# A change to a kernel

A Trainium2 kernel in raw Bass. Each change is traced through the code before it is run; then its result is given, and at the end why.

## The inputs

From the reference program:

~~~python
kernel_name = 'mk_conv_preact_d2_conv_nchw256_r4_c5e8cd'
~~~

The reference program's inputs, by name, type and shape:

~~~text
x: float32 [32, 64, 28, 28]
L0_conv_w1: float32 [256, 64, 3, 3]
L0_conv_bn1_scale: float32 [256]
L0_conv_bn1_bias: float32 [256]
L0_conv_bn1_mean: float32 [256]
L0_conv_bn1_var: float32 [256]
L0_conv_w2: float32 [256, 64, 3, 3]
L0_conv_bn2_scale: float32 [256]
L0_conv_bn2_bias: float32 [256]
L0_conv_bn2_mean: float32 [256]
L0_conv_bn2_var: float32 [256]
L0_conv_lambdas: float32 [4]
L1_conv_masks: float32 [8, 128, 128]
L1_conv_conv_w: float32 [1, 3, 7, 7]
L1_conv_in_gamma: float32 [64]
L1_conv_in_beta: float32 [64]
~~~

## The kernel

This version passes the check below. Parts that the changes do not touch are left out, as marked.

~~~python
from contextlib import ExitStack
import numpy as np
import concourse.bass as bass
from concourse import mybir
ALU = mybir.AluOpType
ACT = mybir.ActivationFunctionType
AX_X = mybir.AxisListType.X
F32 = mybir.dt.float32
BF16 = mybir.dt.bfloat16
F16 = mybir.dt.float16
P = 128
B, C, H, W = 32, 64, 28, 28
HW = H * W
HALF = HW // 2
RH = H // 2
NT = B // 2
G = 4
PW = W + 2
PAD = (H + 2) * PW
PADX = PAD + 32
KS = 5
CH = 4
CP = CH * W
NJ = H // CH
MB, MH, MW = 8, 128, 128
KW = 7
NCH = 3
EPS = 1e-5
ROUND = 1.5 * 2.0 ** 23
SHIFT = 2.0 ** 11
SELECTED = 5.0
K_ID = 0
K_MEAN = K_ID + P
K_PAIR = K_MEAN + 2
K_FOLD = K_PAIR + P
K_SEL = K_FOLD + P
K_RH = K_SEL + 64
K_RW = K_RH + H
K_SCALE = K_RW + CH * CP
K_N = K_SCALE + 1
Q_SCALE, Q_BIAS, Q_MEAN, Q_VAR, Q_LAM, Q_GAMMA, Q_BETA, Q_N = 0, 4, 8, 12, 16, 18, 19, 20
LAST_SKEW = 9
STEPS = NT + LAST_SKEW + 1
class Pair:
    def __init__(self, h, off):
        self.known = isinstance(h, int)
        self.t = h * 2 + off if off else h * 2
        self.half = h + off // 2 if off // 2 else h
        self.par = off % 2
    def runs(self):
        return not self.known or 0 <= self.t < NT
def wait(eng, sem, count):
    if isinstance(count, int) and count <= 0:
        return
    eng.wait_ge(sem, count)
UNITS = ["c1_0", "c1_1", "y", "c1_2", "c1_3", "c2_0", "c2_1"]
SKEW = {"c1": 2, "y": 4, "c2": 3}
def unit_slot(par, name):
    return (len(UNITS) * par + UNITS.index(name)) % 3
def unit_before(step_known, k, par, name):
# ... lines 61 to 71 left out
        if step_known and not 0 <= k - back - SKEW[other.split("_")[0]] < NT:
            continue
        return back, other
def run_steps(eng, first_loop, step):
    for k in range(first_loop):
        step(k // 2, k % 2)
    with eng.Fori(first_loop // 2, NT // 2) as h:
        step(h, 0)
        step(h, 1)
    for k in range(NT, STEPS):
        step(k // 2, k % 2)
def build(nc, x, w1, w2, par, masks, att_w, cst, sel, out):
    x_v = x.rearrange("(t i) c h w -> t (i c) (h w)", i=2)
    out_v = out.rearrange("(t i) c h w -> t (i c) (h w)", i=2)
    m_dram = nc.dram_tensor("mask_rows", (B, HW), F32, kind="Internal").ap()
    a_dram = nc.dram_tensor("attention_rows", (B, HW), F32, kind="Internal").ap()
# ... lines 88 to 90 left out
    with ctx:
        def sb(name, shape, dt):
            return ctx.enter_context(nc.sbuf_tensor(name, shape, dt))
        def sem(name):
            return ctx.enter_context(nc.semaphore(name))
        X = sb("X", [P, NT, HW], F32)
        U = sb("U", [P, 2, PADX], BF16)
        R = sb("R", [P, 2, 2, 2, PAD], BF16)
        relu = sb("relu", [P, 2, HW], BF16)
        S2 = sb("S2", [P, 2, 2, 2, PAD], BF16)
        RD = sb("RD", [P, 2, 2, 2, HW], F16)
        acc0 = sb("acc0", [P, 2, HW], F32)
# ... lines 103 to 135 left out
        cs = sb("cs", [P, K_N], F32)
# ... lines 137 to 143 left out
        shf = sb("shf", [P, 4], F32)
# ... lines 145 to 152 left out
        mfull = sb("mfull", [MH, MB, MW], F32)
        mh = sb("mh", [MW, MB, H], F32)
        mhw = sb("mhw", [CP, MB + 2, NJ], F32)
        mlo = sb("mlo", [CP, MB, NJ], F32)
        mT = sb("mT", [CP, B, NJ], F32)
        mR = sb("mR", [CP, 2, CP], F32)
        w1f = o[:, :, :].rearrange("p a n -> p (a n)")[:, 0:KS * 2 * P]
        w2f = fin[:, :, :].rearrange("p a n -> p (a n)")[:, 0:2 * 9 * 64]
        big = [ctx.enter_context(nc.psum_tensor(f"big{i}", [P, 2, 512], F32)) for i in range(3)]
        small = [ctx.enter_context(nc.psum_tensor(f"small{i}", [P, 512], F32)) for i in range(2)]
# ... lines 163 to 165 left out
        w1_signs, w2_signs, w2_ready = sem("w1_signs"), sem("w2_signs"), sem("w2_ready")
        cleared, prep, prep_pow, bn1_ready = sem("cleared"), sem("prep"), sem("prep_pow"), sem("bn1_ready")
        mix_ready, beta_ready, beta_sum = sem("mix_ready"), sem("beta_ready"), sem("beta_sum")
        mask_h, mask_hs, mask_hw, mask_mix, mask_turned, mask_rows = (
            sem(n) for n in ("mask_h", "mask_hs", "mask_hw", "mask_mix", "mask_turned", "mask_rows"))
# ... lines 171 to 177 left out
        var1, var2, var3 = sem("var1"), sem("var2"), sem("var3")
# ... lines 179 to 183 left out
        conv1_done, relu_done, gated = sem("conv1_done"), sem("relu_done"), sem("gated")
# ... lines 185 to 187 left out
        u_ready, diag_ready, turned, maxed, pooled = (
            sem(n) for n in ("u_ready", "diag_ready", "turned", "maxed", "pooled"))
# ... lines 190 to 206 left out
        def _(sp):
            def load_x(a):
                if not a.runs():
                    return
                waits_apart(sp, a, (x_in[a.par], a.half * 16))
                sp.dma_start(X[:, a.t, :], x_v[a.t]).then_inc(x_in[a.par], 16)
# ... lines 213 to 230 left out
            def load_mask_rows(a):
                if a.par == 0 or not a.runs():
                    return
                waits_apart(sp, a, (att_masked, a.half))
                sp.dma_start(mask_r[:, :], m_group[a.half])\
                  .then_inc(mask_r_in, 16)
            def store_attention(a):
                if a.par == 0 or not a.runs():
                    return
                waits_apart(sp, a, (att_masked, a.half + 1))
                sp.dma_start(a_group[a.half], att_m[:, :]).then_inc(att_stored, 16)
            def load_attention(a):
                if not a.runs():
                    return
                waits_apart(sp, a, (att_stored, (a.half + 1) * 16), (o_ready, a.t - 1))
                for i in range(2):
                    sp.dma_start(att_b[64 * i:64 * i + 64, a.par, :],
                                 a_dram[a.t * 2 + i].partition_broadcast(64)).then_inc(att_bc[a.par], 16)
            def store_out(a):
                if not a.runs():
                    return
                waits_apart(sp, a, (fin_added, a.t + 1))
                sp.dma_start(out_v[a.t], fin[:, a.par, :]).then_inc(stored[a.par], 16)
            def step(h, j):
                if not (isinstance(h, int) and h == 0):
                    load_x(Pair(h, j))
                if Pair(h, j - 8).par == 0:
                    load_attention(Pair(h, j - 8))
                    load_attention(Pair(h, j - 7))
                load_mask(Pair(h, j - 3))
                load_mask_rows(Pair(h, j - 6))
                store_out(Pair(h, j - 10))
                spread_signs(Pair(h, j - 1))
                store_attention(Pair(h, j - 6))
            sp.dma_start(w1f, w1).then_inc(w1_in, 16)
            load_x(Pair(0, 0))
            sp.dma_start(cs[:, :], cst).then_inc(cst_in, 16)
            load_x(Pair(0, 1))
            sp.dma_start(w2f, w2).then_inc(w2_in, 16)
            for k in range(3):
                step(k // 2, k % 2)
            for g in range(2):
                sp.wait_ge(mask_rows, g + 1)
                sp.dma_start(m_dram.rearrange("(g b) (j n) -> g (b j) n", g=2, n=CP)[g], mR[:, g, :])\
                  .then_inc(mask_stored, 16)
            sp.wait_ge(mask_stored, 32)
            for k in range(3, 12):
                step(k // 2, k % 2)
            with sp.Fori(12 // 2, NT // 2) as h:
                step(h, 0)
                step(h, 1)
            for k in range(NT, STEPS + 1):
                step(k // 2, k % 2)
            for i in range(2):
                sp.wait_ge(stored[i], NT // 2 * 16)
        @block.gpsimd
        def _(pool):
            pool.memset(mhalf[:, :], -0.5).then_inc(half_ready, 1)
            pool.memset(U[:, :, :], 0.0).then_inc(cleared, 1)
            pool.memset(S2[:, :, :, :, :], 0.0).then_inc(cleared, 1)
            pool.memset(red[:, :, :, :], 0.0).then_inc(cleared, 1)
            pool.wait_ge(half_ready, 1)
# ... lines 293 to 296 left out
            def power1(a):
                if a.runs():
                    pool.wait_ge(var1, a.t + 1)
                    wait(pool, acc0_ready, a.t - 1)
                    pool.tensor_tensor(r1[:, a.par:a.par + 1], ve1[:, a.par:a.par + 1], mhalf[:, 0:1],
                                       ALU.pow).then_inc(rstd1, 1)
# ... lines 303 to 314 left out
            def mask_column(a):
                if not a.runs():
                    return
                wait(pool, mask_mix, 8)
                wait(pool, att_done, a.half)
                pool.tensor_copy(red[:, 2, 1:NJ + 1, 2 * a.par:2 * a.par + 2].rearrange("p j b -> p b j"),
                                 mT[:, bass.ds(a.t * 2, 2), :])\
                    .then_inc(mask_col, 1)
            def mask_attention(a):
                if a.par == 0 or not a.runs():
                    return
                pool.wait_ge(sigm, a.half + 1)
                pool.wait_ge(mask_r_in, (a.half + 1) * 16)
                wait(pool, att_stored, a.half * 16)
                pool.tensor_tensor(att_m[:, :], att_s[:, :], mask_r[:, :], ALU.mult).then_inc(att_masked, 1)
            def power3(a):
                if a.runs():
                    pool.wait_ge(var3, a.t + 1)
                    wait(pool, affine3, a.t - 1)
                    pool.tensor_tensor(r3[:, a.par:a.par + 1], ve3[:, a.par:a.par + 1], mhalf[:, 0:1],
                                       ALU.pow).then_inc(rstd3, 1)
            def last_sum(a):
                if a.runs():
                    pool.wait_ge(fin_relu, a.t + 1)
                    pool.tensor_tensor(fin[:, a.par, :], fin[:, a.par, :], X[:, a.t, :], ALU.add)\
                        .then_inc(fin_added, 1)
            def step(h, j):
                mask_attention(Pair(h, j - 6))
                power1(Pair(h, j - 1))
                last_sum(Pair(h, j - 10))
                mask_column(Pair(h, j - 5))
                power3(Pair(h, j - 9))
                power2(Pair(h, j - 4))
            for k in range(12):
                step(k // 2, k % 2)
            with pool.Fori(12 // 2, NT // 2) as h:
                step(h, 0)
                step(h, 1)
            for k in range(NT, STEPS + 1):
                step(k // 2, k % 2)
        @block.scalar
        def _(act):
            act.dma_start(prm[:, :], par).then_inc(par_in, 16)
            act.dma_start(mfull[:, :, :], masks.rearrange("b h w -> h b w")).then_inc(mask_in, 16)
            act.dma_start(selz[:, :, :], sel).then_inc(att_in, 16)
            act.dma_start(atw[:, :], att_w).then_inc(att_in, 16)
            act.wait_ge(w1_in, 16)
            act.activation(w1s[:, :, :].rearrange("p k o -> p (k o)"), w1f, ACT.Sign).then_inc(w1_signs, 1)
            def sign_x(a):
                if not a.runs():
                    return
                wait(act, cleared, 1)
                act.wait_ge(mean1, a.t + 1)
                wait(act, spread[a.par], a.half * 64)
                act.activation(U[:, a.par, PW + 1:PW + 1 + H * PW].rearrange("p (h w) -> p h w", w=PW)[:, :, 0:W],
                               X[:, a.t, :].rearrange("p (h w) -> p h w", w=W), ACT.Sign,
                               bias=nm1[:, a.par:a.par + 1]).then_inc(signed, 1)
            def relu_unit(a, n):
                if not a.runs():
                    return
                act.wait_ge(conv1_done, a.t * 4 + n + 1)
                wait(act, gated, a.t * 4 + (n - 1) if n != 1 else a.t * 4)
                q = n % 2
                act.activation(relu[:, n % 2, :].rearrange("p (a n) -> p a n", a=2),
                               big[unit_slot((a.par + SKEW["c1"]) % 2, f"c1_{n}")][:, :, 0:HALF], ACT.Relu,
                               bias=shf[:, q:q + 1], scale=inv[:, q:q + 1]).then_inc(relu_done, 1)
            def start_sum(a):
                if not a.runs():
                    return
                act.wait_ge(bias1, a.t + 1)
                wait(act, y_added, a.t - 1)
                act.activation(acc0[:, a.par, :], X[:, a.t, :], ACT.Identity, bias=b1[:, a.par:a.par + 1],
                               scale=r1[:, a.par:a.par + 1]).then_inc(acc0_ready, 1)
            def sigmoid(a):
                if a.par == 0 or not a.runs():
                    return
                act.wait_ge(att_done, a.half + 1)
                wait(act, att_masked, a.half)
                act.activation(att_s[:, :], small[1][0:4 * NJ, 0:CP], ACT.Sigmoid).then_inc(sigm, 1)
            def last_relu(a):
                if not a.runs():
                    return
                act.wait_ge(affine3, a.t + 1)
                wait(act, stored[a.par], a.half * 16)
                act.activation(fin[:, a.par, :], o[:, a.par, :], ACT.Relu, bias=bi3[:, a.par:a.par + 1],
                               scale=sc3[:, a.par:a.par + 1]).then_inc(fin_relu, 1)
            def step(h, j):
                sigmoid(Pair(h, j - 6))
                relu_unit(Pair(h, j - 2), 0)
                sign_x(Pair(h, j - 1))
                relu_unit(Pair(h, j - 2), 1)
                start_sum(Pair(h, j - 3))
                relu_unit(Pair(h, j - 2), 2)
                relu_unit(Pair(h, j - 2), 3)
                last_relu(Pair(h, j - 9))
            for k in range(2):
                step(0, k)
            act.wait_ge(w2_in, 16)
            act.activation(w2s[:, :, :, :].rearrange("p q t o -> p (q t o)"), w2f, ACT.Sign).then_inc(w2_signs, 1)
            act.wait_ge(bn1_ready, 1)
            for k in range(2, 12):
                step(k // 2, k % 2)
            with act.Fori(12 // 2, NT // 2) as h:
                step(h, 0)
                step(h, 1)
            for k in range(NT, STEPS):
                step(k // 2, k % 2)
        @block.vector
        def _(dve):
# ... lines 424 to 428 left out
            def stats_x(a):
                if not a.runs():
                    return
                waits_apart(dve, a, (x_in[a.par], (a.half + 1) * 16), (local1, a.t), (group1, a.t - 1),
                            (var1, a.t - 1))
                stats_of(a, 0, X[:, a.t, :], stats1, local1, mv1)
# ... lines 435 to 443 left out
            def terms1(a):
                if not a.runs():
                    return
                wait(dve, signed, a.t - 1)
                wait(dve, rstd1, a.t - 1)
                wait(dve, bias1, a.t - 1)
                wait(dve, var1, a.t)
                group_terms(a, mv1, nm1[:, a.par:a.par + 1], small[1], group1, mean1, steps1, ve1, var1)
            def make_bias1(a):
                if not a.runs():
                    return
                dve.wait_ge(rstd1, a.t + 1)
                if a.known and a.t == 0:
                    dve.wait_ge(beta_ready, 1)
                wait(dve, acc0_ready, a.t - 1)
                dve.scalar_tensor_tensor(b1[:, a.par:a.par + 1], nm1[:, a.par:a.par + 1],
                                         r1[:, a.par:a.par + 1], beta[:, :], ALU.mult, ALU.add)\
                   .then_inc(bias1, 1)
            def gate(a, n):
                if not a.runs():
                    return
                dve.wait_ge(relu_done, a.t * 4 + n + 1)
                wait(dve, conv2_done, a.t * 2 - 2)
                i, q = n // 2, n % 2
                dst = S2[:, a.par, i, q, PW + 1:PW + 1 + (H - 1) * PW + W]
                dst = bass.AP(dst.tensor, dst.offset, [list(dst.ap[0]), [PW, H], [1, W]])
                dve.tensor_scalar(dst, relu[:, n % 2, :].rearrange("p (h w) -> p h w", w=W), 0.0, None,
                                  ALU.is_gt).then_inc(gated, 1)
            def split_sums(a, i):
                if not a.runs():
                    return
                dve.wait_ge(conv2_done, a.t * 2 + i + 1)
                wait(dve, y_done, a.t - 1)
                v = big[unit_slot((a.par + SKEW["c2"]) % 2, f"c2_{i}")][:, :, 0:HALF]
                whole = RD[:, a.par, i, 0, :].rearrange("p (a n) -> p a n", a=2)
                dve.tensor_scalar(whole, v, ROUND, ROUND, ALU.add, ALU.subtract).then_inc(rounded, 1)
                dve.wait_ge(rounded, a.t * 2 + i + 1)
                dve.tensor_tensor(RD[:, a.par, i, 1, :].rearrange("p (a n) -> p a n", a=2), whole, v,
                                  ALU.subtract).then_inc(split, 1)
# ... lines 483 to 497 left out
            def terms2(a):
                if not a.runs():
                    return
                wait(dve, var2, a.t)
                wait(dve, rstd2, a.t - 1)
                group_terms(a, mv2, nm2[:, bass.ds(a.t, 1)], small[0], group2, mean2, steps2, ve2, var2)
            def make_u(a):
                if not a.runs():
                    return
                dve.wait_ge(mask_bc[a.par], (a.half + 1) * 32)
                wait(dve, turned, a.t * 3 - 3)
                dve.scalar_tensor_tensor(u[:, a.par, :], X[:, a.t, :], nm2[:, bass.ds(a.t, 1)],
                                         mask_b[:, a.par, :], ALU.add, ALU.mult).then_inc(u_ready, 1)
            def reduce_chunks(a, n):
                if not a.runs():
                    return
                dve.wait_ge(turned, a.t * 3 + n + 1)
                wait(dve, att_done, a.half)
                j0, nj = 3 * n, min(3, NJ - 3 * n)
                ps = small[n % 2][0:CP, 0:nj * (P + 2)].rearrange("p (j m) -> p j m", m=P + 2)
                dst = [red[:, c, 1 + j0:1 + j0 + nj, 2 * a.par:2 * a.par + 2] for c in range(2)]
                dve.tensor_reduce(dst[1], ps[:, :, 0:P].rearrange("p j (i c) -> p j i c", i=2), AX_X, ALU.max)\
                   .then_inc(maxed, 1)
                dve.tensor_copy(dst[0], ps[:, :, P:P + 2]).then_inc(pooled, 1)
            def attend(a):
                if not a.runs():
                    return
# ... lines 525 to 536 left out
            def affine(a):
                if not a.runs():
                    return
                dve.wait_ge(rstd3, a.t + 1)
                dve.tensor_scalar(sc3[:, a.par:a.par + 1], r3[:, a.par:a.par + 1], r2[:, bass.ds(a.t, 1)],
                                  g5[:, 0:1], ALU.mult, ALU.mult).then_inc(steps3, 1)
                dve.wait_ge(steps3, a.t * 3 + 3)
                dve.scalar_tensor_tensor(bi3[:, a.par:a.par + 1], mv3[:, a.par, 0:1], sc3[:, a.par:a.par + 1],
                                         g5[:, 1:2], ALU.mult, ALU.subtract, reverse1=True)\
                   .then_inc(affine3, 1)
            def step(h, j):
                gate(Pair(h, j - 2), 0)
                split_sums(Pair(h, j - 4), 1)
                terms1(Pair(h, j - 1))
                make_bias1(Pair(h, j - 2))
                gate(Pair(h, j - 2), 1)
                finish_block(Pair(h, j - 4))
                reduce_chunks(Pair(h, j - 5), 0)
                gate(Pair(h, j - 2), 2)
                reduce_chunks(Pair(h, j - 5), 1)
                gate(Pair(h, j - 2), 3)
                reduce_chunks(Pair(h, j - 5), 2)
                stats_x(Pair(h, j))
                attend(Pair(h, j - 9))
                split_sums(Pair(h, j - 3), 0)
                terms2(Pair(h, j - 4))
                affine(Pair(h, j - 9))
                make_u(Pair(h, j - 4))
            n_prep = [0]
            def link(ins):
                n_prep[0] += 1
                ins.then_inc(prep, 1)
                dve.wait_ge(prep, n_prep[0])
            def scales():
# ... lines 571 to 574 left out
                link(dve.tensor_tensor(tmp[:, :], prm[:, Q_MEAN:Q_MEAN + 4], inv[:, :], ALU.mult))
                dve.tensor_tensor(shf[:, :], prm[:, Q_BIAS:Q_BIAS + 4], tmp[:, :], ALU.subtract)\
                   .then_inc(bn1_ready, 1)
                dve.wait_ge(bn1_ready, 1)
                link(dve.tensor_tensor(kap[:, :], shf[:, 2:4], prm[:, Q_LAM:Q_LAM + 2], ALU.mult))
                dve.tensor_tensor(kaps[:, :], kap[:, 0:1], kap[:, 1:2], ALU.add).then_inc(beta_sum, 1)
                link(dve.tensor_tensor(alpha[:, 0:1], inv[:, 3:4], prm[:, Q_LAM + 1:Q_LAM + 2], ALU.mult))
# ... lines 582 to 589 left out
            def mix_weights():
# ... lines 591 to 595 left out
                dve.wait_ge(beta_sum, 2)
                dve.tensor_copy(beta[:, :], small[0][:, 0:1]).then_inc(beta_ready, 1)
            def scale_w2():
                dve.wait_ge(w2_signs, 1)
                dve.tensor_scalar(w2t[:, :, :, :].rearrange("p q t o -> p (q t o)"),
                                  w2s[:, :, :, :].rearrange("p q t o -> p (q t o)"),
                                  cs[:, K_SCALE:K_SCALE + 1], None, ALU.mult).then_inc(w2_ready, 1)
            def mask_work():
                dve.wait_ge(mask_h, 1)
                dve.tensor_copy(mh[:, :, :].rearrange("p b h -> p (b h)"), big[2][:, 0, 0:MB * H])\
                   .then_inc(mask_hs, 1)
                dve.wait_ge(mask_hw, 1)
                ps = big[2][0:CP, 1, 0:MB * NJ].rearrange("p (b j) -> p b j", j=NJ)
                dve.tensor_copy(mhw[:, 1:MB + 1, :], ps).then_inc(mask_hs, 1)
                dve.tensor_copy(mhw[:, 0, :], ps[:, 0, :]).then_inc(mask_hs, 1)
                dve.tensor_copy(mhw[:, MB + 1, :], ps[:, MB - 1, :]).then_inc(mask_hs, 1)
                dve.wait_ge(mask_hs, 4)
                n_r = B // MB
                m_v = mT[:, :, :].rearrange("p (b r) j -> p b r j", r=n_r)
# ... lines 615 to 621 left out
                    dve.scalar_tensor_tensor(m_v[:, :, r, :], mhw[:, lo + 1:lo + 1 + MB, :], hi_w, mlo[:, :, :],
                                             ALU.mult, ALU.add).then_inc(mask_mix, 1)
                    dve.wait_ge(mask_mix, 2 * r + 2)
                for g in range(2):
                    dve.wait_ge(mask_turned, g + 1)
                    dve.tensor_copy(mR[:, g, :], big[2][0:CP, g, 0:CP]).then_inc(mask_rows, 1)
            def band_work():
                dve.wait_ge(band_made, 1)
                n = NCH * 3 * CH
                for i in range(2):
                    dve.tensor_copy(band[:, :, RH * i:RH * (i + 1)],
                                    big[1][0:CP, i, 0:RH * n].rearrange("p (w c) -> p c w", c=n))\
                       .then_inc(band_ready, 1)
            step(0, 0)
            scales()
            step(0, 1)
            dve.wait_ge(cleared, 3)
            mix_weights()
            scale_w2()
            mask_work()
            band_work()
            for k in range(2, 12):
                step(k // 2, k % 2)
            with dve.Fori(12 // 2, NT // 2) as h:
                step(h, 0)
                step(h, 1)
            for k in range(NT, STEPS):
                step(k // 2, k % 2)
        @block.tensor
        def _(pe):
            def group_stats(a, mv, local, ps, group):
                pe.wait_ge(local, a.t + 1)
                pe.matmul(ps[:, 0:2], cs[:, K_PAIR:K_PAIR + P], mv[:, a.par, :], start=True, stop=True)\
                  .then_inc(group, 1)
            def after_sigmoid(h, off):
                b = Pair(h, off if off % 2 else off - 1)
                if b.runs():
                    pe.wait_ge(sigm, b.half + 1)
            def stats_x(a):
                if not a.runs():
                    return
                b = Pair(a.h, a.off - 5)
                if b.runs():
                    pe.wait_ge(pooled, b.t * 3 + 2)
                after_sigmoid(a.h, a.off - 5)
                wait(pe, var1, a.t)
                group_stats(a, mv1, local1, small[1], group1)
            def stats_x1(a):
                if not a.runs():
                    return
                b = Pair(a.h, a.off - 1)
                if b.runs():
                    pe.wait_ge(pooled, b.t * 3 + 3)
                group_stats(a, mv2, local2, small[0], group2)
            def free_big(name, h, j):
                known = isinstance(h, int)
# ... lines 678 to 692 left out
            def conv1(h, j, n):
# ... lines 694 to 701 left out
                for hh in range(2):
                    for s, (copy, dy, dx) in enumerate(taps):
                        mm = pe.matmul(acc[:, hh, 0:HALF], w1s[:, s, q * P:(q + 1) * P],
                                       window(RH * hh, dy, dx, R[:, a.par, i, copy, :]),
                                       start=(s == 0), stop=(s == KS - 1))
                mm.then_inc(conv1_done, 1)
            def conv2(h, j, i):
                a = Pair(h, j - SKEW["c2"])
                if not a.runs():
                    return
                free_big(f"c2_{i}", h, j)
                pe.wait_ge(gated, a.t * 4 + 2 * i + 2)
                acc = big[unit_slot(j, f"c2_{i}")]
                for hh in range(2):
                    for t in range(9):
                        for q in range(2):
                            mm = pe.matmul(acc[64 * q:64 * q + 64, hh, 0:HALF], w2t[:, q, t, :],
                                           window(RH * hh, t // 3, t % 3, S2[:, a.par, i, q, :]),
                                           start=(t == 0), stop=(t == 8))
                mm.then_inc(conv2_done, 1)
            def mix(h, j):
                a = Pair(h, j - SKEW["y"])
# ... lines 724 to 728 left out
                for hh in range(2):
                    for m in range(6):
                        for i in range(2):
                            mm = pe.matmul(acc[64 * i:64 * i + 64, hh, 0:HALF], wa[:, m // 3, m % 3, :],
                                           RD[:, a.par, i, m // 3, HALF * hh:HALF * (hh + 1)],
                                           start=(m == 0), stop=(m == 5))
                mm.then_inc(y_done, 1)
            def turn(a, n):
                if not a.runs():
                    return
                if n == 0:
                    pe.wait_ge(u_ready, a.t + 1)
                    pe.wait_ge(diag_ready, a.t + 1)
                elif n == 1:
                    after_sigmoid(a.h, a.off - 1)
                    b = Pair(a.h, a.off + 4)
                    if b.runs():
                        pe.wait_ge(var1, b.t + 1)
                else:
                    pe.wait_ge(pooled, a.t * 3 + 1)
                for j in range(3 * n, min(3 * n + 3, NJ)):
                    at = (j - 3 * n) * (P + 2)
                    mm = pe.matmul(small[n % 2][0:CP, at:at + P + 2], u[:, a.par, CP * j:CP * (j + 1)],
                                   diag[:, a.par, :], start=True, stop=True)
                mm.then_inc(turned, 1)
            def attention(a):
                if a.par == 0 or not a.runs():
                    return
                pe.wait_ge(pooled, a.t * 3 + 3)
                pe.wait_ge(mask_col, a.t + 1)
                b = Pair(a.h, a.off + 4)
                if b.runs():
                    pe.wait_ge(var1, b.t + 1)
                for m in range(9):
                    c, dj = m // 3, m % 3
                    mm = pe.matmul(small[1][0:4 * NJ, 0:CP], red[:, c, dj:dj + NJ, :].rearrange("p j b -> p (j b)"),
                                   band[:, m * CH:(m + 1) * CH, :].rearrange("p k w -> p (k w)"),
                                   start=(m == 0), stop=(m == 8))
                mm.then_inc(att_done, 1)
            def step(h, j):
                def at(skew):
                    a = Pair(h, j - skew)
                    a.h, a.off = h, j - skew
                    return a
                attention(at(6))
                conv1(h, j, 0)
                stats_x(at(1))
                conv1(h, j, 1)
                mix(h, j)
                turn(at(5), 0)
                conv1(h, j, 2)
                turn(at(5), 1)
                conv1(h, j, 3)
                turn(at(5), 2)
                conv2(h, j, 0)
                stats_x1(at(4))
                conv2(h, j, 1)
            def resize_mask():
                pe.wait_ge(mask_in, 16)
                for b in range(MB):
                    mm = pe.matmul(big[2][:, 0, b * H:(b + 1) * H], mfull[:, b, :], cs[:, K_RH:K_RH + H],
                                   start=True, stop=True)
                mm.then_inc(mask_h, 1)
            def resize_mask_w():
                pe.wait_ge(mask_hs, 1)
                for k in range(CH):
                    mm = pe.matmul(big[2][0:CP, 1, 0:MB * NJ], cs[:, K_RW + CP * k:K_RW + CP * (k + 1)],
                                   mh[:, :, k:H:CH], start=(k == 0), stop=(k == CH - 1))
                mm.then_inc(mask_hw, 1)
            def band_matrices():
                pe.wait_ge(att_in, 32)
                n = NCH * 3 * CH
                for w in range(W):
                    mm = pe.matmul(big[1][0:CP, w // RH, (w % RH) * n:(w % RH + 1) * n],
                                   selz[:, w, :], atw[:, :], start=True, stop=True)
                mm.then_inc(band_made, 1)
            def turn_mask():
                pe.wait_ge(mask_mix, 8)
                for g in range(2):
                    pe.matmul(big[2][0:CP, g, 0:CP], mT[:, 16 * g:16 * g + 16, :].rearrange("p b j -> p (b j)"),
                              cs[0:CP, K_ID:K_ID + CP], start=True, stop=True).then_inc(mask_turned, 1)
            pe.wait_ge(cst_in, 16)
            step(0, 0)
            step(0, 1)
            resize_mask()
            pe.wait_ge(beta_sum, 1)
            pe.matmul(small[0][:, 0:1], cs[:, K_FOLD:K_FOLD + P], kaps[:, :], start=True, stop=True)\
              .then_inc(beta_sum, 1)
            resize_mask_w()
            band_matrices()
            turn_mask()
            pe.wait_ge(mask_rows, 2)
            pe.wait_ge(band_ready, 2)
            pe.wait_ge(beta_ready, 1)
            pe.wait_ge(w1_signs, 1)
            step(1, 0)
            pe.wait_ge(w2_ready, 1)
            pe.wait_ge(mix_ready, 6)
            for k in range(3, 10):
                step(k // 2, k % 2)
            with pe.Fori(10 // 2, NT // 2) as h:
                step(h, 0)
                step(h, 1)
            for k in range(NT, STEPS):
# ... lines 833 to 837 left out
    at = (np.arange(n_out, dtype=f) + f(0.5)) * inv - f(0.5)
# ... lines 839 to 858 left out
def kernel(x, L0_conv_w1, L0_conv_bn1_scale, L0_conv_bn1_bias, L0_conv_bn1_mean, L0_conv_bn1_var, L0_conv_w2,
# ... lines 860 to 872 left out
    for at, one, two in ((Q_SCALE, L0_conv_bn1_scale, L0_conv_bn2_scale), (Q_BIAS, L0_conv_bn1_bias, L0_conv_bn2_bias),
                         (Q_MEAN, L0_conv_bn1_mean, L0_conv_bn2_mean), (Q_VAR, L0_conv_bn1_var, L0_conv_bn2_var)):
# ... lines 875 to 877 left out
    prm[:, Q_GAMMA] = np.tile(np.asarray(L1_conv_in_gamma), 2)
    prm[:, Q_BETA] = np.tile(np.asarray(L1_conv_in_beta), 2)
# ... lines 880 to 893 left out
    args = {n: nc.dram_tensor(f"in_{n}", a.shape, mybir.dt.from_np(a.dtype), kind="ExternalInput").ap()
            for n, a in arrays.items()}
    out = nc.dram_tensor("out", (B, C, H, W), F32, kind="ExternalOutput").ap()
# ... lines 897 to 900 left out
~~~

## The check

Each version is built for the chip and then run in the instruction-level simulator with its race detector on. The run must end, and the outputs must be finite and agree with the reference within bounds. A version can fail by a data race, a semaphore race, a deadlock, NaN or inf, wrong values, a read of memory that it has not written, or a refusal by the build. The simulator fills memory that was never written with NaN and refuses most reads of bytes that still belong to an earlier tile. The race detector takes semaphore waits and drains, with what follows from them, as order. Queue order serves between TensorE's matmuls and transposes, except in the row-tile case below; on another engine it does not order a compute instruction's write after an earlier compute instruction's read, whatever the distance. It also counts as data races, when nothing orders them, two engines on one PSUM bank and 32-partition quadrant, reads included; two matmuls from different row tiles of one tiling mode into one bank and quadrant; and two Pool instructions in which different Q7 cores both read or both write the same 16 partitions, the cores being counted from each operand's start partition. A wait on an engine's compute instruction covers its earlier compute instructions. Most reads of SBUF or PSUM bytes last written under another tensor's name are refused, padding included.

## Change 1, to the kernel above

~~~diff
--- before.py
+++ after.py
@@ -39,8 +39,9 @@
 K_SCALE = K_RW + CH * CP
 K_N = K_SCALE + 1
 Q_SCALE, Q_BIAS, Q_MEAN, Q_VAR, Q_LAM, Q_GAMMA, Q_BETA, Q_N = 0, 4, 8, 12, 16, 18, 19, 20
-LAST_SKEW = 9
-STEPS = NT + LAST_SKEW + 1
+LAST_SKEW = 7
+STEPS = NT + LAST_SKEW
+FIRST_LOOP = 8
 class Pair:
     def __init__(self, h, off):
         self.known = isinstance(h, int)
@@ -53,8 +54,8 @@
     if isinstance(count, int) and count <= 0:
         return
     eng.wait_ge(sem, count)
-UNITS = ["c1_0", "c1_1", "y", "c1_2", "c1_3", "c2_0", "c2_1"]
-SKEW = {"c1": 2, "y": 4, "c2": 3}
+UNITS = ["c1_0", "c1_1", "c2_0", "y", "c1_2", "c1_3", "c2_1"]
+SKEW = {"c1": 1, "y": 3, "c2": 2}
 def unit_slot(par, name):
     return (len(UNITS) * par + UNITS.index(name)) % 3
 def unit_before(step_known, k, par, name):
@@ -72,14 +73,6 @@
         if step_known and not 0 <= k - back - SKEW[other.split("_")[0]] < NT:
             continue
         return back, other
-def run_steps(eng, first_loop, step):
-    for k in range(first_loop):
-        step(k // 2, k % 2)
-    with eng.Fori(first_loop // 2, NT // 2) as h:
-        step(h, 0)
-        step(h, 1)
-    for k in range(NT, STEPS):
-        step(k // 2, k % 2)
 def build(nc, x, w1, w2, par, masks, att_w, cst, sel, out):
     x_v = x.rearrange("(t i) c h w -> t (i c) (h w)", i=2)
     out_v = out.rearrange("(t i) c h w -> t (i c) (h w)", i=2)
@@ -96,7 +89,7 @@
         X = sb("X", [P, NT, HW], F32)
         U = sb("U", [P, 2, PADX], BF16)
         R = sb("R", [P, 2, 2, 2, PAD], BF16)
-        relu = sb("relu", [P, 2, HW], BF16)
+        relu = sb("relu", [P, G, HW], BF16)
         S2 = sb("S2", [P, 2, 2, 2, PAD], BF16)
         RD = sb("RD", [P, 2, 2, 2, HW], F16)
         acc0 = sb("acc0", [P, 2, HW], F32)
@@ -252,34 +245,33 @@
                 waits_apart(sp, a, (fin_added, a.t + 1))
                 sp.dma_start(out_v[a.t], fin[:, a.par, :]).then_inc(stored[a.par], 16)
             def step(h, j):
-                if not (isinstance(h, int) and h == 0):
-                    load_x(Pair(h, j))
-                if Pair(h, j - 8).par == 0:
-                    load_attention(Pair(h, j - 8))
-                    load_attention(Pair(h, j - 7))
+                load_x(Pair(h, j + 2))
+                load_mask_rows(Pair(h, j - 4))
                 load_mask(Pair(h, j - 3))
-                load_mask_rows(Pair(h, j - 6))
-                store_out(Pair(h, j - 10))
-                spread_signs(Pair(h, j - 1))
-                store_attention(Pair(h, j - 6))
+                store_attention(Pair(h, j - 5))
+                if Pair(h, j - 5).par == 1:
+                    load_attention(Pair(h, j - 6))
+                    load_attention(Pair(h, j - 5))
+                spread_signs(Pair(h, j))
+                store_out(Pair(h, j - 7))
             sp.dma_start(w1f, w1).then_inc(w1_in, 16)
             load_x(Pair(0, 0))
             sp.dma_start(cs[:, :], cst).then_inc(cst_in, 16)
             load_x(Pair(0, 1))
             sp.dma_start(w2f, w2).then_inc(w2_in, 16)
-            for k in range(3):
-                step(k // 2, k % 2)
+            for k in range(2):
+                step(0, k)
             for g in range(2):
                 sp.wait_ge(mask_rows, g + 1)
                 sp.dma_start(m_dram.rearrange("(g b) (j n) -> g (b j) n", g=2, n=CP)[g], mR[:, g, :])\
                   .then_inc(mask_stored, 16)
             sp.wait_ge(mask_stored, 32)
-            for k in range(3, 12):
+            for k in range(2, FIRST_LOOP):
                 step(k // 2, k % 2)
-            with sp.Fori(12 // 2, NT // 2) as h:
+            with sp.Fori(FIRST_LOOP // 2, (NT - 2) // 2) as h:
                 step(h, 0)
                 step(h, 1)
-            for k in range(NT, STEPS + 1):
+            for k in range(NT - 2, STEPS):
                 step(k // 2, k % 2)
             for i in range(2):
                 sp.wait_ge(stored[i], NT // 2 * 16)
@@ -339,18 +331,18 @@
                     pool.tensor_tensor(fin[:, a.par, :], fin[:, a.par, :], X[:, a.t, :], ALU.add)\
                         .then_inc(fin_added, 1)
             def step(h, j):
-                mask_attention(Pair(h, j - 6))
-                power1(Pair(h, j - 1))
-                last_sum(Pair(h, j - 10))
-                mask_column(Pair(h, j - 5))
-                power3(Pair(h, j - 9))
-                power2(Pair(h, j - 4))
-            for k in range(12):
+                mask_attention(Pair(h, j - 5))
+                mask_column(Pair(h, j - 4))
+                power3(Pair(h, j - 7))
+                power1(Pair(h, j))
+                last_sum(Pair(h, j - 7))
+                power2(Pair(h, j - 3))
+            for k in range(FIRST_LOOP):
                 step(k // 2, k % 2)
-            with pool.Fori(12 // 2, NT // 2) as h:
+            with pool.Fori(FIRST_LOOP // 2, NT // 2) as h:
                 step(h, 0)
                 step(h, 1)
-            for k in range(NT, STEPS + 1):
+            for k in range(NT, STEPS):
                 step(k // 2, k % 2)
         @block.scalar
         def _(act):
@@ -373,9 +365,9 @@
                 if not a.runs():
                     return
                 act.wait_ge(conv1_done, a.t * 4 + n + 1)
-                wait(act, gated, a.t * 4 + (n - 1) if n != 1 else a.t * 4)
+                wait(act, gated, a.t * 4 + n - 3 if n != 3 else a.t * 4)
                 q = n % 2
-                act.activation(relu[:, n % 2, :].rearrange("p (a n) -> p a n", a=2),
+                act.activation(relu[:, n, :].rearrange("p (a n) -> p a n", a=2),
                                big[unit_slot((a.par + SKEW["c1"]) % 2, f"c1_{n}")][:, :, 0:HALF], ACT.Relu,
                                bias=shf[:, q:q + 1], scale=inv[:, q:q + 1]).then_inc(relu_done, 1)
             def start_sum(a):
@@ -399,22 +391,21 @@
                 act.activation(fin[:, a.par, :], o[:, a.par, :], ACT.Relu, bias=bi3[:, a.par:a.par + 1],
                                scale=sc3[:, a.par:a.par + 1]).then_inc(fin_relu, 1)
             def step(h, j):
-                sigmoid(Pair(h, j - 6))
-                relu_unit(Pair(h, j - 2), 0)
-                sign_x(Pair(h, j - 1))
-                relu_unit(Pair(h, j - 2), 1)
-                start_sum(Pair(h, j - 3))
-                relu_unit(Pair(h, j - 2), 2)
-                relu_unit(Pair(h, j - 2), 3)
-                last_relu(Pair(h, j - 9))
-            for k in range(2):
-                step(0, k)
+                sigmoid(Pair(h, j - 5))
+                relu_unit(Pair(h, j - 1), 0)
+                relu_unit(Pair(h, j - 1), 1)
+                start_sum(Pair(h, j - 2))
+                sign_x(Pair(h, j))
+                last_relu(Pair(h, j - 7))
+                relu_unit(Pair(h, j - 1), 2)
+                relu_unit(Pair(h, j - 1), 3)
+            step(0, 0)
             act.wait_ge(w2_in, 16)
             act.activation(w2s[:, :, :, :].rearrange("p q t o -> p (q t o)"), w2f, ACT.Sign).then_inc(w2_signs, 1)
             act.wait_ge(bn1_ready, 1)
-            for k in range(2, 12):
+            for k in range(1, FIRST_LOOP):
                 step(k // 2, k % 2)
-            with act.Fori(12 // 2, NT // 2) as h:
+            with act.Fori(FIRST_LOOP // 2, NT // 2) as h:
                 step(h, 0)
                 step(h, 1)
             for k in range(NT, STEPS):
@@ -467,7 +458,7 @@
                 i, q = n // 2, n % 2
                 dst = S2[:, a.par, i, q, PW + 1:PW + 1 + (H - 1) * PW + W]
                 dst = bass.AP(dst.tensor, dst.offset, [list(dst.ap[0]), [PW, H], [1, W]])
-                dve.tensor_scalar(dst, relu[:, n % 2, :].rearrange("p (h w) -> p h w", w=W), 0.0, None,
+                dve.tensor_scalar(dst, relu[:, n, :].rearrange("p (h w) -> p h w", w=W), 0.0, None,
                                   ALU.is_gt).then_inc(gated, 1)
             def split_sums(a, i):
                 if not a.runs():
@@ -514,7 +505,7 @@
                 dve.wait_ge(turned, a.t * 3 + n + 1)
                 wait(dve, att_done, a.half)
                 j0, nj = 3 * n, min(3, NJ - 3 * n)
-                ps = small[n % 2][0:CP, 0:nj * (P + 2)].rearrange("p (j m) -> p j m", m=P + 2)
+                ps = small[n // 2][0:CP, 0:nj * (P + 2)].rearrange("p (j m) -> p j m", m=P + 2)
                 dst = [red[:, c, 1 + j0:1 + j0 + nj, 2 * a.par:2 * a.par + 2] for c in range(2)]
                 dve.tensor_reduce(dst[1], ps[:, :, 0:P].rearrange("p j (i c) -> p j i c", i=2), AX_X, ALU.max)\
                    .then_inc(maxed, 1)
@@ -545,23 +536,23 @@
                                          g5[:, 1:2], ALU.mult, ALU.subtract, reverse1=True)\
                    .then_inc(affine3, 1)
             def step(h, j):
-                gate(Pair(h, j - 2), 0)
-                split_sums(Pair(h, j - 4), 1)
-                terms1(Pair(h, j - 1))
-                make_bias1(Pair(h, j - 2))
-                gate(Pair(h, j - 2), 1)
-                finish_block(Pair(h, j - 4))
-                reduce_chunks(Pair(h, j - 5), 0)
-                gate(Pair(h, j - 2), 2)
-                reduce_chunks(Pair(h, j - 5), 1)
-                gate(Pair(h, j - 2), 3)
-                reduce_chunks(Pair(h, j - 5), 2)
+                split_sums(Pair(h, j - 3), 1)
                 stats_x(Pair(h, j))
-                attend(Pair(h, j - 9))
-                split_sums(Pair(h, j - 3), 0)
-                terms2(Pair(h, j - 4))
-                affine(Pair(h, j - 9))
-                make_u(Pair(h, j - 4))
+                gate(Pair(h, j - 1), 0)
+                attend(Pair(h, j - 7))
+                gate(Pair(h, j - 1), 1)
+                reduce_chunks(Pair(h, j - 4), 0)
+                make_bias1(Pair(h, j - 1))
+                split_sums(Pair(h, j - 2), 0)
+                terms1(Pair(h, j))
+                affine(Pair(h, j - 7))
+                finish_block(Pair(h, j - 3))
+                reduce_chunks(Pair(h, j - 4), 1)
+                gate(Pair(h, j - 1), 2)
+                gate(Pair(h, j - 1), 3)
+                reduce_chunks(Pair(h, j - 4), 2)
+                terms2(Pair(h, j - 3))
+                make_u(Pair(h, j - 3))
             n_prep = [0]
             def link(ins):
                 n_prep[0] += 1
@@ -575,6 +566,7 @@
                 link(dve.tensor_tensor(tmp[:, :], prm[:, Q_MEAN:Q_MEAN + 4], inv[:, :], ALU.mult))
                 dve.tensor_tensor(shf[:, :], prm[:, Q_BIAS:Q_BIAS + 4], tmp[:, :], ALU.subtract)\
                    .then_inc(bn1_ready, 1)
+            def mix_scales():
                 dve.wait_ge(bn1_ready, 1)
                 link(dve.tensor_tensor(kap[:, :], shf[:, 2:4], prm[:, Q_LAM:Q_LAM + 2], ALU.mult))
                 dve.tensor_tensor(kaps[:, :], kap[:, 0:1], kap[:, 1:2], ALU.add).then_inc(beta_sum, 1)
@@ -602,10 +594,10 @@
                                   cs[:, K_SCALE:K_SCALE + 1], None, ALU.mult).then_inc(w2_ready, 1)
             def mask_work():
                 dve.wait_ge(mask_h, 1)
-                dve.tensor_copy(mh[:, :, :].rearrange("p b h -> p (b h)"), big[2][:, 0, 0:MB * H])\
+                dve.tensor_copy(mh[:, :, :].rearrange("p b h -> p (b h)"), small[0][:, 0:MB * H])\
                    .then_inc(mask_hs, 1)
                 dve.wait_ge(mask_hw, 1)
-                ps = big[2][0:CP, 1, 0:MB * NJ].rearrange("p (b j) -> p b j", j=NJ)
+                ps = small[1][0:CP, 0:MB * NJ].rearrange("p (b j) -> p b j", j=NJ)
                 dve.tensor_copy(mhw[:, 1:MB + 1, :], ps).then_inc(mask_hs, 1)
                 dve.tensor_copy(mhw[:, 0, :], ps[:, 0, :]).then_inc(mask_hs, 1)
                 dve.tensor_copy(mhw[:, MB + 1, :], ps[:, MB - 1, :]).then_inc(mask_hs, 1)
@@ -622,27 +614,31 @@
                     dve.scalar_tensor_tensor(m_v[:, :, r, :], mhw[:, lo + 1:lo + 1 + MB, :], hi_w, mlo[:, :, :],
                                              ALU.mult, ALU.add).then_inc(mask_mix, 1)
                     dve.wait_ge(mask_mix, 2 * r + 2)
+            def keep_mask_rows():
                 for g in range(2):
                     dve.wait_ge(mask_turned, g + 1)
-                    dve.tensor_copy(mR[:, g, :], big[2][0:CP, g, 0:CP]).then_inc(mask_rows, 1)
+                    dve.tensor_copy(mR[:, g, :], small[g][0:CP, 0:CP]).then_inc(mask_rows, 1)
             def band_work():
                 dve.wait_ge(band_made, 1)
                 n = NCH * 3 * CH
                 for i in range(2):
                     dve.tensor_copy(band[:, :, RH * i:RH * (i + 1)],
-                                    big[1][0:CP, i, 0:RH * n].rearrange("p (w c) -> p c w", c=n))\
+                                    small[i][0:CP, 0:RH * n].rearrange("p (w c) -> p c w", c=n))\
                        .then_inc(band_ready, 1)
+            scales()
             step(0, 0)
-            scales()
-            step(0, 1)
-            dve.wait_ge(cleared, 3)
+            mix_scales()
             mix_weights()
             scale_w2()
             mask_work()
+            dve.wait_ge(cleared, 3)
+            step(0, 1)
+            keep_mask_rows()
+            step(1, 0)
             band_work()
-            for k in range(2, 12):
+            for k in range(3, FIRST_LOOP):
                 step(k // 2, k % 2)
-            with dve.Fori(12 // 2, NT // 2) as h:
+            with dve.Fori(FIRST_LOOP // 2, NT // 2) as h:
                 step(h, 0)
                 step(h, 1)
             for k in range(NT, STEPS):
@@ -653,8 +649,9 @@
                 pe.wait_ge(local, a.t + 1)
                 pe.matmul(ps[:, 0:2], cs[:, K_PAIR:K_PAIR + P], mv[:, a.par, :], start=True, stop=True)\
                   .then_inc(group, 1)
-            def after_sigmoid(h, off):
-                b = Pair(h, off if off % 2 else off - 1)
+            def after_sigmoid(a):
+                off = a.step - 5
+                b = Pair(a.h, off if off % 2 else off - 1)
                 if b.runs():
                     pe.wait_ge(sigm, b.half + 1)
             def stats_x(a):
@@ -662,8 +659,8 @@
                     return
                 b = Pair(a.h, a.off - 5)
                 if b.runs():
-                    pe.wait_ge(pooled, b.t * 3 + 2)
-                after_sigmoid(a.h, a.off - 5)
+                    pe.wait_ge(pooled, b.t * 3 + 3)
+                after_sigmoid(a)
                 wait(pe, var1, a.t)
                 group_stats(a, mv1, local1, small[1], group1)
             def stats_x1(a):
@@ -671,7 +668,7 @@
                     return
                 b = Pair(a.h, a.off - 1)
                 if b.runs():
-                    pe.wait_ge(pooled, b.t * 3 + 3)
+                    pe.wait_ge(pooled, b.t * 3 + 2)
                 group_stats(a, mv2, local2, small[0], group2)
             def free_big(name, h, j):
                 known = isinstance(h, int)
@@ -705,14 +702,17 @@
                                        window(RH * hh, dy, dx, R[:, a.par, i, copy, :]),
                                        start=(s == 0), stop=(s == KS - 1))
                 mm.then_inc(conv1_done, 1)
-            def conv2(h, j, i):
+            def conv2(h, j, i, between=lambda: None):
                 a = Pair(h, j - SKEW["c2"])
                 if not a.runs():
+                    between()
                     return
                 free_big(f"c2_{i}", h, j)
                 pe.wait_ge(gated, a.t * 4 + 2 * i + 2)
                 acc = big[unit_slot(j, f"c2_{i}")]
                 for hh in range(2):
+                    if hh == 1:
+                        between()
                     for t in range(9):
                         for q in range(2):
                             mm = pe.matmul(acc[64 * q:64 * q + 64, hh, 0:HALF], w2t[:, q, t, :],
@@ -739,16 +739,17 @@
                 if n == 0:
                     pe.wait_ge(u_ready, a.t + 1)
                     pe.wait_ge(diag_ready, a.t + 1)
+                    pe.wait_ge(var2, a.t + 1)
                 elif n == 1:
-                    after_sigmoid(a.h, a.off - 1)
+                    pe.wait_ge(pooled, a.t * 3 + 1)
+                else:
                     b = Pair(a.h, a.off + 4)
                     if b.runs():
                         pe.wait_ge(var1, b.t + 1)
-                else:
-                    pe.wait_ge(pooled, a.t * 3 + 1)
+                    after_sigmoid(a)
                 for j in range(3 * n, min(3 * n + 3, NJ)):
                     at = (j - 3 * n) * (P + 2)
-                    mm = pe.matmul(small[n % 2][0:CP, at:at + P + 2], u[:, a.par, CP * j:CP * (j + 1)],
+                    mm = pe.matmul(small[n // 2][0:CP, at:at + P + 2], u[:, a.par, CP * j:CP * (j + 1)],
                                    diag[:, a.par, :], start=True, stop=True)
                 mm.then_inc(turned, 1)
             def attention(a):
@@ -756,9 +757,6 @@
                     return
                 pe.wait_ge(pooled, a.t * 3 + 3)
                 pe.wait_ge(mask_col, a.t + 1)
-                b = Pair(a.h, a.off + 4)
-                if b.runs():
-                    pe.wait_ge(var1, b.t + 1)
                 for m in range(9):
                     c, dj = m // 3, m % 3
                     mm = pe.matmul(small[1][0:4 * NJ, 0:CP], red[:, c, dj:dj + NJ, :].rearrange("p j b -> p (j b)"),
@@ -768,65 +766,68 @@
             def step(h, j):
                 def at(skew):
                     a = Pair(h, j - skew)
-                    a.h, a.off = h, j - skew
+                    a.h, a.off, a.step = h, j - skew, j
                     return a
-                attention(at(6))
+                attention(at(5))
                 conv1(h, j, 0)
-                stats_x(at(1))
                 conv1(h, j, 1)
+                turn(at(4), 0)
+                conv2(h, j, 0)
+                stats_x(at(0))
                 mix(h, j)
-                turn(at(5), 0)
+                turn(at(4), 1)
                 conv1(h, j, 2)
-                turn(at(5), 1)
                 conv1(h, j, 3)
-                turn(at(5), 2)
-                conv2(h, j, 0)
-                stats_x1(at(4))
-                conv2(h, j, 1)
+                turn(at(4), 2)
+                conv2(h, j, 1, lambda: stats_x1(at(3)))
             def resize_mask():
                 pe.wait_ge(mask_in, 16)
                 for b in range(MB):
-                    mm = pe.matmul(big[2][:, 0, b * H:(b + 1) * H], mfull[:, b, :], cs[:, K_RH:K_RH + H],
+                    mm = pe.matmul(small[0][:, b * H:(b + 1) * H], mfull[:, b, :], cs[:, K_RH:K_RH + H],
                                    start=True, stop=True)
                 mm.then_inc(mask_h, 1)
             def resize_mask_w():
                 pe.wait_ge(mask_hs, 1)
                 for k in range(CH):
-                    mm = pe.matmul(big[2][0:CP, 1, 0:MB * NJ], cs[:, K_RW + CP * k:K_RW + CP * (k + 1)],
+                    mm = pe.matmul(small[1][0:CP, 0:MB * NJ], cs[:, K_RW + CP * k:K_RW + CP * (k + 1)],
                                    mh[:, :, k:H:CH], start=(k == 0), stop=(k == CH - 1))
                 mm.then_inc(mask_hw, 1)
             def band_matrices():
                 pe.wait_ge(att_in, 32)
                 n = NCH * 3 * CH
                 for w in range(W):
-                    mm = pe.matmul(big[1][0:CP, w // RH, (w % RH) * n:(w % RH + 1) * n],
+                    mm = pe.matmul(small[w // RH][0:CP, (w % RH) * n:(w % RH + 1) * n],
                                    selz[:, w, :], atw[:, :], start=True, stop=True)
                 mm.then_inc(band_made, 1)
             def turn_mask():
                 pe.wait_ge(mask_mix, 8)
                 for g in range(2):
-                    pe.matmul(big[2][0:CP, g, 0:CP], mT[:, 16 * g:16 * g + 16, :].rearrange("p b j -> p (b j)"),
+                    pe.matmul(small[g][0:CP, 0:CP], mT[:, 16 * g:16 * g + 16, :].rearrange("p b j -> p (b j)"),
                               cs[0:CP, K_ID:K_ID + CP], start=True, stop=True).then_inc(mask_turned, 1)
             pe.wait_ge(cst_in, 16)
             step(0, 0)
-            step(0, 1)
-            resize_mask()
             pe.wait_ge(beta_sum, 1)
             pe.matmul(small[0][:, 0:1], cs[:, K_FOLD:K_FOLD + P], kaps[:, :], start=True, stop=True)\
               .then_inc(beta_sum, 1)
+            pe.wait_ge(beta_ready, 1)
+            resize_mask()
+            pe.wait_ge(var1, 1)
             resize_mask_w()
+            pe.wait_ge(w1_signs, 1)
+            pe.wait_ge(mask_hs, 4)
+            step(0, 1)
+            pe.wait_ge(var1, 2)
+            turn_mask()
+            pe.wait_ge(w2_ready, 1)
+            pe.wait_ge(mask_rows, 2)
+            step(1, 0)
+            pe.wait_ge(var1, 3)
             band_matrices()
-            turn_mask()
-            pe.wait_ge(mask_rows, 2)
             pe.wait_ge(band_ready, 2)
-            pe.wait_ge(beta_ready, 1)
-            pe.wait_ge(w1_signs, 1)
-            step(1, 0)
-            pe.wait_ge(w2_ready, 1)
             pe.wait_ge(mix_ready, 6)
-            for k in range(3, 10):
+            for k in range(3, FIRST_LOOP):
                 step(k // 2, k % 2)
-            with pe.Fori(10 // 2, NT // 2) as h:
+            with pe.Fori(FIRST_LOOP // 2, NT // 2) as h:
                 step(h, 0)
                 step(h, 1)
             for k in range(NT, STEPS):
~~~

### Trace

1. Hunks in order:
   - LAST_SKEW 9→7, STEPS 26→23, FIRST_LOOP=8. UNITS is reordered, SKEW becomes 1/3/2, and `run_steps` goes.
   - `relu` has 4 slots instead of 2, in SBUF.
   - SP: order, skews, loop bounds.
   - Pool: order and skews.
   - Act: `gated` count, `relu` slot, order, prologue.
   - DVE: `relu` slot, `small[n // 2]`, step order, `scales` split in two, mask and band setup moved from `big` to `small`, `cleared` wait later.
   - PE: `after_sigmoid`, `pooled` counts, `between` in conv2, `turn` waits and banks, a wait dropped in `attention`, new order and prologue.

2. `relu` slots. Does `relu_unit` t,n overwrite a slot still being read? Slot n was last read by `gate` (t-1,n), increment 4(t-1)+n+1 = 4t+n-3. The wait is that number for n = 0, 1, 2, and 4t for n=3, which is equal. Growth is 2*784*2 = 3136 B per partition; X takes 50176 B, and the total cannot be formed from the printed lines.

3. `big` slots. For an even step c1_0, c1_1, c2_0, y, c1_2, c1_3, c2_1 take 0,1,2,0,1,2,0; for an odd step 1,2,0,1,2,0,1. PE issues them in that order. Readers use `(a.par + SKEW["c1"]) % 2` and `(a.par + SKEW["c2"]) % 2`, which is the issuing step's parity. The counts in `free_big`, `unit_before` and the reader in `finish_block` are left out. Can a slot's drain wait on later PE work? Even c1_1 needs slot 1 from c2_1 of the step before, drained by `split_sums(Pair(h, j - 3), 1)`, the first DVE call of the step. c1_3 on an odd step follows c2_0, drained by `split_sums(Pair(h, j - 2), 0)`, needing only conv2 already issued. c2_1 follows y, drained by `finish_block`, ahead of the gates. No cycle there.

4. `small[0]` in step k. `turn` n=0 of pair k-4 follows `stats_x1` of pair k-4 (step k-1); the new `pe.wait_ge(var2, a.t + 1)` covers the DVE read. n=1 shares the bank and waits `pooled, a.t * 3 + 1`, after chunk 0 is read. `stats_x1` of pair k-3 waits `pooled, b.t * 3 + 2` with b = k-4. Columns: 3*130 = 390 of 512. All three uses are ordered.

5. `small[1]`. Users: attention (k-5 odd), stats_x(k), `turn` n=2 of pair k-4. Attention lost its `var1` wait; is stats_x(k-1) still being read? The preceding `turn` n=2 at step k-1 waited on `var1` of its off+4, pair k-1, so that wait already lies on PE. Attention waits `pooled, a.t * 3 + 3`, covering chunk 2. stats_x waits pooled of k-5 and `after_sigmoid`: at k=8, off=3, half 1, sigm≥2; at k=9, off 4 becomes 3, again 2. `turn` n=2 waits var1 of pair k and the sigmoid. At k≥16 stats_x does not run; n=1 has waited 3t+1, beyond all counts of the previous pair, and the sigmoid wait remains.

6. Prologue banks. stats_x(0) uses small[1]. The fold matmul to small[0] is followed by `beta_ready`, then resize_mask. `resize_mask_w` waits var1 1 and mask_hs 1. `mask_hs` 4 precedes step(0,1), whose stats_x(1) reuses small[1]. `turn_mask` waits var1 2 and mask_mix 8; `mask_rows` 2 precedes step(1,0); var1 3 precedes band_matrices (14*36 = 504 columns); `band_ready` 2 precedes step 3, whose stats_x1(0) is small[0]'s next use. Each reuse has its wait.

7. Prologue progress. DVE: scales, step(0,0) (group1 from PE step 0), mix_scales, mix_weights (beta_sum 2 from PE), scale_w2 (w2_signs after sign_x(0), which needs mean1), mask_work, step(0,1). PE step(0,1) runs conv1 of pair 0, needing SP's `spread_signs` of pair 0; its stats_x(1) needs local1 2, near the head of DVE step(0,1). Then turn_mask and `keep_mask_rows` match, and step(1,0) and band_work match. SP stores mask rows after step(0,1), which waits for signed 2. No cycle.

8. The later `cleared` wait. Gate writes S2 first in DVE step(0,1), after `dve.wait_ge(cleared, 3)`. But Pool's `mask_column` writes `red` after Pool's memset, and `mask_mix` 8 no longer follows DVE's own wait for `cleared` 3. Is that pair ordered? `mask_column` of pair 0 is at Pool step 4; `power1` at Pool step 1 waited var1 2, produced by DVE after `cleared` 3. That chain orders them.

9. Middle trip k=10, cross-engine. Pool: mask_attention(5) needs sigm 3, from attention(5) at PE step 10, from pooled 18 at DVE step 9 and mask_col 6 at Pool step 9. SP: store_attention(5), then load_attention(4) and (5); the latter wants o_ready 4, attend(3), at DVE step 10 behind only split_sums, stats_x and gate(9,0). Gate needs conv1(9), fed by spread_signs(9) in SP step 9. spread_signs(10) then needs terms1(10), following group1 11 from PE after conv2(8,0). affine(3) needs power3(3), which Pool reaches before power1(10). last_sum(3) and store_out(3) follow last_relu(3), after sign_x(10). Nothing waits on a later step.

10. DVE neighbours. `terms2` now stands directly before `make_u`, which reads nm2; affine formerly lay between. Is nm2's write still ordered? `group_terms` is left out, but in steps 4 to 8 of the passing version attend and affine did not run, so the same adjacency was already met there. `rounded` counts stay in sequence: (k-3,1), then (k-2,0).

11. Ends. The SP loop covers k=8..13, loading X up to 15; k=14.. loads nothing. Pair 15: attention at k=20, load at 20, attend, last_relu, last_sum and store_out at 22 = STEPS-1. conv2 does not run at k=18, yet stats_x1(15) does, since `between()` is called on the early return. In conv2 that call sits between two closed accumulation groups in separate banks, and it waits on finish_block(k-3), whose mix is already issued.

12. Attention buffers: `att_b` pair e is loaded at step e+6 and read at e+7; pair e+1 at e+6 and read at e+8. `mask_r` for pair p loads at p+4, after masking of p-2 at p+3. Distances hold.

13. Weighing: no fault was found. The riskiest new access is `turn` n=0 writing small[0] just after stats_x1, closed by `pe.wait_ge(var2, a.t + 1)`. The residue is the unseen `free_big` and `finish_block`. The forecast is a pass.

Verdict before the run: it passes the check (chance of passing: 77 in 100).

### Result

The version passed the check.

## Why change 1 passed

A near version failed with a data race:

~~~text
RaceCondition: Single-core race (core 0)
READ(shf) without proper synchronization with prior op WRITE(shf) which is DVE instruction #11, but this READ is only synchronized with DVE instructions through #4.
Prior Instruction I-1063 : DVE TensorTensor wait:S[prep]>=3 out=[dt.float32@shf_set:[[4, 128], [1, 4]]] in=[dt.float32@prm_set+4:[[20, 128], [1, 4]], dt.float32@tmp_set:[[4, 128], [1, 4]]] op=AluOpType.subtract  update:S[bn1_ready]++1
[cut]
~~~

From that version to this one (the hunks that bear on the fault; 8 others are left out):

~~~diff
--- before.py
+++ after.py
@@ -400,10 +400,9 @@
                 relu_unit(Pair(h, j - 1), 2)
                 relu_unit(Pair(h, j - 1), 3)
-            for k in range(2):
-                step(0, k)
+            step(0, 0)
             act.wait_ge(w2_in, 16)
             act.activation(w2s[:, :, :, :].rearrange("p q t o -> p (q t o)"), w2f, ACT.Sign).then_inc(w2_signs, 1)
             act.wait_ge(bn1_ready, 1)
-            for k in range(2, FIRST_LOOP):
+            for k in range(1, FIRST_LOOP):
                 step(k // 2, k % 2)
             with act.Fori(FIRST_LOOP // 2, NT // 2) as h:
@@ -568,4 +567,5 @@
                 dve.tensor_tensor(shf[:, :], prm[:, Q_BIAS:Q_BIAS + 4], tmp[:, :], ALU.subtract)\
                    .then_inc(bn1_ready, 1)
+            def mix_scales():
                 dve.wait_ge(bn1_ready, 1)
                 link(dve.tensor_tensor(kap[:, :], shf[:, 2:4], prm[:, Q_LAM:Q_LAM + 2], ALU.mult))
@@ -623,15 +624,18 @@
                 for i in range(2):
                     dve.tensor_copy(band[:, :, RH * i:RH * (i + 1)],
-                                    big[1][0:CP, i, 0:RH * n].rearrange("p (w c) -> p c w", c=n))\
+                                    small[i][0:CP, 0:RH * n].rearrange("p (w c) -> p c w", c=n))\
                        .then_inc(band_ready, 1)
+            scales()
             step(0, 0)
-            scales()
-            step(0, 1)
-            dve.wait_ge(cleared, 3)
+            mix_scales()
             mix_weights()
             scale_w2()
             mask_work()
+            dve.wait_ge(cleared, 3)
+            step(0, 1)
+            keep_mask_rows()
+            step(1, 0)
             band_work()
-            for k in range(2, FIRST_LOOP):
+            for k in range(3, FIRST_LOOP):
                 step(k // 2, k % 2)
             with dve.Fori(FIRST_LOOP // 2, NT // 2) as h:
~~~

The place most easily broken is ScalarE's first read of `shf` and `inv`, which VectorE computes in `scales`. With `SKEW["c1"]` at 1, `relu_unit(Pair(h, j - 1), 0)` first runs for pair 0 at step 1, with `bias=shf[:, q:q + 1]`. In the version that passes, ScalarE runs only `step(0, 0)`, where no relu unit runs. It then executes `act.wait_ge(bn1_ready, 1)` and takes `range(1, FIRST_LOOP)`. The increment sits on the subtract that writes `shf`.

The near version ran `for k in range(2): step(0, k)` before that wait. Its message names that subtract, DVE instruction #11 (I-1063, `update:S[bn1_ready]++1`), and a read synchronized only through #4. The reader's line is cut; likely it is the first relu activation. The `conv1_done` wait there did not bring #11 into order. The original kernel had the same prologue, but skew 2 put the first relu at step 2, behind the wait.

The earlier wait did not stall in the run: in the printed code `scales()` now comes first on VectorE's queue, and `mix_scales` is split off behind `step(0, 0)`. The `w2s` sign also moved ahead of ScalarE's step 1; left behind it, `scale_w2` would wait on `sign_x` of pair 1, which needs VectorE's later `step(0, 1)` (not run).

The rule is the message's, and the Trainium skill's overview agrees: engines run in parallel and synchronize only through semaphores.

On a chip. No chip run of this version is shown, and a pass in the simulator leaves that open.

The trace in hindsight. The forecast was right. What decided it was the tracing of reuse and progress in steps 4 to 9, but no step names `shf`, `inv` or `bn1_ready`; step 7 walks the prologue without ScalarE's moved wait, so the near version's fault would have gone unseen.

Step 3 is false in "drained by `finish_block`, ahead of the gates": VectorE's step issues `gate(Pair(h, j - 1), 0)` and `gate(Pair(h, j - 1), 1)` before it; only gates 2 and 3 come after.

Step 3 leaves `free_big` unseen, step 10 rests on `group_terms` and the passing order, and steps 7, 9 and 11 touch `spread_signs`, `attend` and `finish_block`, also left out. The pass settles those doubts for the simulator.

To carry over. When a pipeline skew shrinks, find the first step at which each stage now runs, and check that every one-time setup wait that the stage relies on still stands before it on that engine's queue; then check that the wait's producer does not itself need that step.
